# A change to a kernel

A Trainium2 kernel in Tile for eight cores. Each change is traced through the code before it is run; then its result is given, and at the end why.

## The inputs

From the reference program:

~~~python
kernel_name = 'mk_perceiver_d1_seqx_r4_1a2707'
~~~

The reference program's inputs, by name, type and shape, before any split over the cores:

~~~text
x: bfloat16 [4, 256, 256]
ctx_768: bfloat16 [4, 4096, 192]
L0_xattn_wq: bfloat16 [256, 256]
L0_xattn_bq: bfloat16 [256]
L0_xattn_wk: bfloat16 [256, 192]
L0_xattn_bk: bfloat16 [256]
L0_xattn_wv: bfloat16 [256, 192]
L0_xattn_bv: bfloat16 [256]
L0_xattn_wo: bfloat16 [256, 256]
L0_xattn_bo: bfloat16 [256]
L0_attn_w_qkv: bfloat16 [256, 768]
L0_attn_b_qkv: bfloat16 [768]
L0_attn_w_out: bfloat16 [256, 256]
L0_attn_b_out: bfloat16 [256]
L0_ffn_Wr: bfloat16 [256, 16]
L0_ffn_br: bfloat16 [16]
L0_ffn_W1: bfloat16 [16, 256, 1024]
L0_ffn_b1: bfloat16 [16, 1024]
L0_ffn_W2: bfloat16 [16, 1024, 256]
L0_ffn_b2: bfloat16 [16, 256]
~~~

## The kernel

This version passes the check below.

~~~python
import numpy as np
import ml_dtypes
import concourse.bass as bass
import concourse.tile as tile
from concourse import mybir
BF = mybir.dt.bfloat16
F32 = mybir.dt.float32
AF = mybir.ActivationFunctionType
ALU = mybir.AluOpType
ALL = [list(range(8))]
EPS = 1e-5
SEL = 672
NWARM = 7
LIMIT = 60.0
ND = 6
def input_shard_spec():
    b = ("core_a", "core_b")
    return {
        "x": (b, None, None),
        "ctx_768": (b, None, None),
        "L0_xattn_wq": ("hbm", None),
        "L0_xattn_bq": ("hbm",),
        "L0_xattn_wk": ("hbm", None),
        "L0_xattn_bk": ("hbm",),
        "L0_xattn_wv": ("hbm", None),
    }
def _consts():
    c = np.zeros((128, 652), np.float32)
    p = np.arange(128)
    c[p, p] = 1.0
    c[p, 128 + 127 - p] = 1.0
    c[p, 256 + p // 16] = 0.25
    c[p, 392 + (p // 16) % 4] = 0.25
    c[[0, 32], 396:524] = 1.0
    c[:, 524:652] = 1.0
    q = np.arange(64)
    key = np.arange(128)[:, None]
    c[:, 264:328] = np.where(np.where(key < 32, q + key + 1, np.abs(q - (key - 32))) <= 32, 0.0, -1e30)
    c[:, 328:392] = np.where(np.abs(32 + q - key) <= 32, 0.0, -1e30)
    return c
def _sels():
    out = np.zeros((2, 128, SEL), np.float32)
    for h in range(2):
        o = out[h]
        for s in range(160):
            half, d = (1 - h, s) if s < 32 else (h, s - 32)
            if s < 128:
                if d < 64:
                    o[half * 64 + d, s] = 1.0
                else:
                    o[half * 32 + d - 64, 128 + s] = 1.0
            else:
                o[half * 32 + d - 96, 256 + s - 128] = 1.0
            if half == 0:
                o[127 - d, 288 + s] = 1.0
            else:
                o[d, 448 + s] = 1.0
        r = np.arange(64)
        o[r, 608 + (63 - r if h == 0 else r)] = 1.0
    return np.concatenate([out[0], out[1]], axis=1)
def kernel(tc, ins, outs):
    nc = tc.nc
    bf = ml_dtypes.bfloat16
    cst_d = nc.inline_tensor(_consts().astype(bf), name="cst_d")
    sel_d = nc.inline_tensor(_sels().astype(bf), name="sel_d")
    pid = nc.partition_id()
    with tc.sbuf_pool(name="flagp", bufs=1) as F:
        flag = F.tile([1, 1], mybir.dt.int32, name="flag")
        forward(tc, ins, outs, cst_d, sel_d, pid, flag)
        redo = nc.values_load(flag[0:1, 0:1], min_val=0, max_val=1)
        with tc.If(redo != 0, preferred_fallthrough_block=False):
            forward(tc, ins, outs, cst_d, sel_d, pid, None)
def forward(tc, ins, outs, cst_d, sel_d, pid, flag):
    safe = flag is None
    nc = tc.nc
    out = outs[0]
    v, act, pe, pool = nc.vector, nc.scalar, nc.tensor, nc.gpsimd
    g = lambda n: ins[n]
    from contextlib import ExitStack
    with ExitStack() as st:
        W = st.enter_context(tc.sbuf_pool(name="wp", bufs=1))
        S = st.enter_context(tc.sbuf_pool(name="sp", bufs=1))
        early = tc.sbuf_pool(name="early", bufs=1)
        EP = early.__enter__()
        PS = st.enter_context(tc.psum_pool(name="ps", bufs=2))
        PA = st.enter_context(tc.psum_pool(name="pa", bufs=1))
        PM = st.enter_context(tc.psum_pool(name="pm", bufs=2))
        par = pid % 2
        def misc(shape, dt=F32):
            return PM.tile(shape, dt, name="misc", tag="misc")
        x_t = W.tile([128, 2, 256], BF, name="x_t")
        cst = W.tile([128, 652], BF, name="cst")
        wq_n = EP.tile([128, 256], BF, name="wq_n")
        wk_n = EP.tile([128, 192], BF, name="wk_n")
        wv_n = EP.tile([128, 192], BF, name="wv_n")
        bTb = W.tile([128, 16], BF, name="bTb")
        b1n = W.tile([128, 128], BF, name="b1n")
        ctx_n = EP.tile([128, 32, 192], BF, name="ctx_n")
        ctx_v = g("ctx_768")[0].rearrange("(p k) d -> p k d", k=32)
        sel = W.tile([128, SEL], BF, name="sel")
        wo_n = W.tile([128, 2, 256], BF, name="wo_n")
        wqkv = W.tile([128, 2, 768], BF, name="wqkv")
        wout = W.tile([128, 2, 256], BF, name="wout")
        wr_b = W.tile([128, 2, 16], BF, name="wr_b")
        bo_b = W.tile([128, 256], BF, name="bo_b")
        bout_b = W.tile([128, 256], BF, name="bout_b")
        br_b = W.tile([64, 16], BF, name="br_b")
        b2n = W.tile([128, 256], BF, name="b2n")
        NR = 10 if safe else 12
        W1a = W.tile([128, NR, 2, 1024], BF, name="W1a")
        W2a = W.tile([128, NR, 8, 256], BF, name="W2a")
        xbp = W.tile([128, 256], BF, name="xbp")
        warm = W.tile([128, 512], BF, name="warm")
        v.memset(warm[:], 0.0)
        eps_t = W.tile([128, 1], F32, name="eps_t")
        v.memset(eps_t[:], EPS)
        nc.sync.dma_start(out=x_t[:], in_=g("x")[0].rearrange("(h p) d -> p h d", p=128))
        act.dma_start(out=cst[:], in_=cst_d[:, :])
        nc.sync.dma_start(out=ctx_n[:, 0:4, :], in_=ctx_v[:, 0:4, :])
        act.dma_start(out=wk_n[:], in_=g("L0_xattn_wk")[:, :])
        nc.sync.dma_start(out=wq_n[:], in_=g("L0_xattn_wq")[:, :])
        act.dma_start(out=wv_n[:], in_=g("L0_xattn_wv")[:, :])
        act.preload_act_table_set("natural_log_exp_and_others")
        pool.dma_start(out=bTb[:, 0:1], in_=g("L0_xattn_bq")[:].unsqueeze(1))
        pool.dma_start(out=bTb[:, 1:2], in_=g("L0_xattn_bk")[:].unsqueeze(1))
        V_t = EP.tile([128, 32, 8, 17], BF, name="V_t")
        pool.dma_start(out=bTb[:, 2:4], in_=g("L0_xattn_bv")[:].rearrange("(t p) -> p t", p=128), allow_slow_non_contiguous=True)
        pool.dma_start(out=bTb[:, 4:10], in_=g("L0_attn_b_qkv")[:].rearrange("(t p) -> p t", p=128), allow_slow_non_contiguous=True)
        V2 = W.tile([128, 2, 16, 17], BF, name="V2")
        pool.memset(V_t[:, :, :, 16:17], 1.0)
        pool.memset(V2[:, :, :, 16:17], 1.0)
        pool.memset(b2n[:], 0.0)
        pool.memset(xbp[:], 0.0)
        for c0, c1 in ((4, 8), (8, 16), (16, 24), (24, 32)):
            nc.sync.dma_start(out=ctx_n[:, c0:c1, :], in_=ctx_v[:, c0:c1, :])
        nc.sync.dma_start(out=sel[:], in_=sel_d[:, bass.ds(par * SEL, SEL)])
        nc.sync.dma_start(out=wo_n[:], in_=g("L0_xattn_wo")[:, :].rearrange("(t p) d -> p t d", p=128))
        nc.sync.dma_start(out=wqkv[:], in_=g("L0_attn_w_qkv")[:, :].rearrange("(t p) d -> p t d", p=128))
        nc.sync.dma_start(out=wout[:], in_=g("L0_attn_w_out")[:, :].rearrange("(t p) d -> p t d", p=128))
        nc.sync.dma_start(out=wr_b[:], in_=g("L0_ffn_Wr")[:, :].rearrange("(t p) d -> p t d", p=128))
        nc.sync.dma_start(out=b1n[:], in_=g("L0_ffn_b1")[:, :].rearrange("e (m p) -> (e m) p", p=128))
        nc.sync.dma_start(out=b2n[0:16, :], in_=g("L0_ffn_b2")[:, :])
        nc.sync.dma_start(out=bo_b[:], in_=g("L0_xattn_bo")[:].unsqueeze(0).to_broadcast([128, 256]))
        nc.sync.dma_start(out=bout_b[:], in_=g("L0_attn_b_out")[:].unsqueeze(0).to_broadcast([128, 256]))
        nc.sync.dma_start(out=br_b[:], in_=g("L0_ffn_br")[:].unsqueeze(0).to_broadcast([64, 16]))
        W1s = [W1a[:, e] for e in range(NR)]
        W2s = [W2a[:, e] for e in range(NR)]
        def load_expert(e):
            nc.sync.dma_start(out=W1s[e], in_=g("L0_ffn_W1")[e].rearrange("(k p) h -> p k h", p=128))
            nc.sync.dma_start(out=W2s[e], in_=g("L0_ffn_W2")[e].rearrange("(m p) d -> p m d", p=128))
        for e in range(NR):
            load_expert(e)
        ident = cst[:, 0:128]
        flip = cst[:, 128:256]
        bd = cst[:, 256:264]
        bd4 = cst[:, 392:396]
        on2 = cst[:, 396:524]
        maskE = cst[:, 264:328]
        maskL = cst[:, 328:392]
        ones = cst[:, 524:652]
        def rstd_of(var, n, w, name):
            r = S.tile([n, w, 1], F32, name=name)
            act.activation(out=r[:], in_=var, func=AF.Ln, bias=eps_t[0:n, :], scale=1.0)
            act.activation(out=r[:], in_=r[:], func=AF.Exp, scale=-0.5)
            return r
        def ln_stats(src, n, name):
            bs = S.tile([n, 6], F32, name=name + "_bs")
            mv = S.tile([n, 2], F32, name=name + "_mv")
            v.bn_stats(out=bs[:], in_=src)
            v.bn_aggr(out=mv[:], in_=bs[:])
            return mv
        def ln_apply(src, mv, n, dst, name):
            r = rstd_of(mv[:, 1:2].unsqueeze(1), n, 1, name + "_r")
            v.tensor_scalar(out=dst, in0=src, scalar1=mv[:, 0:1], scalar2=r[:, 0, :], op0=ALU.subtract, op1=ALU.mult)
        def pre(shape, dt=F32):
            return PS.tile(shape, dt, name="pre", tag="ps")
        def keep_warm(n):
            wm = PA.tile([128, 512], F32, name="wm", tag="acc1")
            for _ in range(n):
                pe.matmul(wm[:], lhsT=warm[:, 0:128], rhs=warm[:], start=True, stop=True)
        keep_warm(NWARM)
        xh = EP.tile([128, 2, 256], BF, name="xh")
        bs1 = S.tile([128, 2, 6], F32, name="bs1")
        mv1 = S.tile([128, 2, 2], F32, name="mv1")
        for h in range(2):
            v.bn_stats(out=bs1[:, h, :], in_=x_t[:, h, :])
        for h in range(2):
            v.bn_aggr(out=mv1[:, h, :], in_=bs1[:, h, :])
        r1 = rstd_of(mv1[:, :, 1:2], 128, 2, "r1")
        bT = W.tile([128, 16], F32, name="bT")
        pool.tensor_copy(out=bT[:, 0:2], in_=bTb[:, 0:2])
        wkvT = EP.tile([96, 4, 128], BF, name="wkvT")
        KT = EP.tile([128, 4096], BF, name="KT")
        def w_T(i, w):
            w_ps = pre([96, 2, 128], BF)
            for k in range(2):
                pe.transpose(out=w_ps[:, k, :], in_=w[:, k * 96:(k + 1) * 96], identity=ident)
            act.copy(out=wkvT[:, 2 * i:2 * i + 2, :], in_=w_ps[:])
        def proj(gi):
            t_ps = misc([96, 2, 4, 128], BF)
            for c in range(2):
                for kk in range(4):
                    pe.transpose(out=t_ps[:, c, kk, :], in_=ctx_n[:, gi * 4 + kk, c * 96:(c + 1) * 96], identity=ident)
            cT = EP.tile([96, 2, 512], BF, name="cT", bufs=2)
            v.tensor_copy(out=cT[:], in_=t_ps[:].rearrange("p c k n -> p c (k n)"))
            yield
            k_ps = misc([128, 512])
            for c in range(2):
                pe.matmul(k_ps[:], lhsT=wkvT[:, c, :], rhs=cT[:, c, :], start=(c == 0), stop=(c == 1))
            KTg = KT[:, gi * 512:(gi + 1) * 512]
            if gi == 0:
                act.activation(out=KTg, in_=k_ps[:], func=AF.Identity, bias=bT[:, 1:2], scale=1.0)
            else:
                v.tensor_scalar(out=KTg, in0=k_ps[:], scalar1=bT[:, 1:2], scalar2=None, op0=ALU.add)
            if not safe:
                pool.tensor_tensor(out=ctx_n[:, gi * 4:gi * 4 + 4, 0:128], in0=KTg.rearrange("p (k n) -> p k n", n=128),
                                   in1=KTg.rearrange("p (k n) -> p k n", n=128), op=ALU.mult)
            yield
            v_ps = misc([128, 4, 128])
            for kk in range(4):
                for c in range(2):
                    pe.matmul(v_ps[:, kk, :], lhsT=cT[:, c, kk * 128:(kk + 1) * 128], rhs=wkvT[:, 2 + c, :],
                              start=(c == 0), stop=(c == 1))
            v.tensor_copy(out=V_t[:, gi * 4:gi * 4 + 4, :, 0:16].rearrange("p k i d -> p (k i) d"),
                          in_=v_ps[:].rearrange("p k (i d) -> p (k i) d", d=16))
            yield
        w_T(0, wk_n)
        p0 = proj(0)
        next(p0)
        for h in range(2):
            v.tensor_scalar(out=xh[:, h, :], in0=x_t[:, h, :], scalar1=mv1[:, h, 0:1], scalar2=r1[:, h, :],
                            op0=ALU.subtract, op1=ALU.mult)
        wq_ps = pre([128, 2, 128], BF)
        for k in range(2):
            pe.transpose(out=wq_ps[:, k, :], in_=wq_n[:, k * 128:(k + 1) * 128], identity=ident)
        wqT = EP.tile([128, 2, 128], BF, name="wqT")
        act.copy(out=wqT[:], in_=wq_ps[:])
        xT = EP.tile([128, 2, 256], BF, name="xT")
        QA = EP.tile([128, 4, 128], BF, name="QA")
        QB = EP.tile([128, 4, 64], BF, name="QB")
        QC = EP.tile([128, 8, 64], BF, name="QC")
        def query(lo, hi, parts, alloc):
            n = hi - lo
            xT_ps = alloc([128, 2, n])
            for k in range(2):
                for o, d0, w in parts:
                    for h in range(2):
                        pe.matmul(xT_ps[:, k, o + h * w:o + (h + 1) * w], lhsT=xh[:, h, k * 128:(k + 1) * 128],
                                  rhs=(ident if h else flip)[:, d0:d0 + w], start=True, stop=True)
            (act.copy if lo == 0 else v.tensor_copy)(out=xT[:, :, lo:hi], in_=xT_ps[:])
            q_ps = alloc([128, n])
            for k in range(2):
                pe.matmul(q_ps[:], lhsT=wqT[:, k, :], rhs=xT[:, k, lo:hi], start=(k == 0), stop=(k == 1))
            return q_ps
        def spread(Q, q, n, m, w):
            v.scalar_tensor_tensor(out=Q[:], in0=q.unsqueeze(1).to_broadcast([128, w, n]), scalar=bT[:, 0:1],
                                   in1=m.unsqueeze(2).to_broadcast([128, w, n]), op0=ALU.add, op1=ALU.mult)
        qA = query(0, 128, ((0, 0, 64),), pre)
        spread(QA, qA[:], 128, bd4, 4)
        next(p0)
        w_T(1, wv_n)
        p1 = proj(1)
        next(p1)
        keep_warm(1)
        bnd = W.tile([128, 6], BF, name="bnd")
        if not safe:
            pool.memset(bnd[:], 0.0)
        def bound(j, n, ap):
            v.tensor_reduce(out=bnd[0:n, j:j + 1], in_=ap, axis=mybir.AxisListType.X, op=ALU.max)
        def sq_norms(dst, sq):
            for i, x in enumerate(sq):
                pe.matmul(dst, lhsT=x, rhs=bd, start=(i == 0), stop=(i == len(sq) - 1))
        def shifts(heads, n, tiles, name):
            mx = S.tile([n, len(heads), 4], F32, name="mx_" + name)
            neg = S.tile([n, len(heads)], BF, name="neg_" + name)
            D = EP.tile([n, len(heads), n], BF, name="D_" + name)
            for i, (lhsT, rhs) in enumerate(heads):
                for t in range(tiles):
                    ps = pre([n, 2, 512])
                    for b in range(2):
                        c = (2 * t + b) * 512
                        pe.matmul(ps[:, b, :], lhsT=lhsT, rhs=rhs[:, c:c + 512], start=True, stop=True)
                    v.tensor_reduce(out=mx[:, i, t:t + 1], in_=ps[:].rearrange("p b n -> p (b n)"), axis=mybir.AxisListType.X, op=ALU.max)
            v.tensor_reduce(out=neg[:], in_=mx[:], axis=mybir.AxisListType.X, op=ALU.max)
            v.tensor_scalar(out=neg[:], in0=neg[:], scalar1=-1.0, scalar2=None, op0=ALU.mult)
            v.tensor_tensor(out=D[:], in0=ident[0:n, 0:n].unsqueeze(1).to_broadcast([n, len(heads), n]),
                            in1=neg[:].unsqueeze(2).to_broadcast([n, len(heads), n]), op=ALU.mult)
            return D
        DX = {}
        def shift(dst, X, h0, h1):
            D = DX[X]
            pe.matmul(dst, lhsT=ones[0:D.shape[0], :], rhs=D[:, h0:h1, :].rearrange("p i q -> p (i q)"), start=True, stop=False,
                      skip_group_check=True)
        accs = [PA.tile([128, 512], F32, name="acc%d" % i) for i in range(2)]
        accA = [a[:, 0:136].rearrange("p (i d) -> p i d", d=17) for a in accs]
        accB = [a[:, 136:272].rearrange("p (j d) -> p j d", d=34) for a in accs]
        accC = accs[0][:, 272:408].rearrange("p (j d) -> p j d", d=34)
        started = [False, False]
        def av64(accX, cols, rhs, last):
            for kh in range(2):
                r = slice(64 * kh, 64 * kh + 64)
                pe.matmul(accX[kh], lhsT=cols[r], rhs=rhs[r], start=not started[kh], stop=last, skip_group_check=True)
                started[kh] = True
        def unit_A(kt):
            ps = PS.tile([128, 2, 512], F32, name="ps")
            for rr in range(2):
                r = slice(64 * rr, 64 * rr + 64)
                if safe:
                    shift(ps[:, rr, :], "A", 4 * rr, 4 * rr + 4)
                pe.matmul(ps[:, rr, :], lhsT=KT[r, kt * 128:(kt + 1) * 128],
                          rhs=QA[r].rearrange("p i q -> p (i q)"), start=not safe, stop=True, skip_group_check=safe)
            eS = EP.tile([128, 8, 128], BF, name="eS", bufs=4)
            act.activation(out=eS[:].rearrange("p i q -> p (i q)"), in_=ps[:].rearrange("p b n -> p (b n)"), func=AF.Exp)
            def av():
                for i in range(8):
                    av64([a[:, i, :] for a in accA], eS[:, i, :], V_t[:, kt, i, :], kt == 31)
            return av
        def unit_B(kt):
            ps = PS.tile([128, 2, 512], F32, name="ps")
            if safe:
                for rr in range(2):
                    D = DX["B"]
                    pe.matmul(ps[:, rr, :], lhsT=ones[0:64, :], start=True, stop=False, skip_group_check=True,
                              rhs=D[:, 4 * rr:4 * rr + 4, :].rearrange("p i q -> p (i q)").unsqueeze(1).to_broadcast([64, 2, 256]))
            for b in range(2):
                for rr in range(2):
                    r = slice(64 * rr, 64 * rr + 64)
                    pe.matmul(ps[:, rr, 256 * b:256 * b + 256], lhsT=KT[r, (kt + b) * 128:(kt + b + 1) * 128],
                              rhs=QB[r].rearrange("p i q -> p (i q)"), start=not safe, stop=True, skip_group_check=safe)
            eS = EP.tile([128, 2, 2, 2, 128], BF, name="eS", bufs=4)
            act.activation(out=eS[:].rearrange("p r b j q -> p (r b j q)"), in_=ps[:].rearrange("p b n -> p (b n)"), func=AF.Exp)
            def av():
                for b in range(2):
                    for j in range(4):
                        av64([a[:, j, :] for a in accB], eS[:, j // 2, b, j % 2, :],
                             V_t[:, kt + b, 2 * j:2 * j + 2, :].rearrange("p i d -> p (i d)"), kt + b == 31)
            return av
        def unit_C(kt):
            ps = PS.tile([128, 2, 512], F32, name="ps")
            for b in range(2):
                if safe:
                    shift(ps[:, b, :], "C", 0, 8)
                pe.matmul(ps[:, b, :], lhsT=KT[:, (kt + b) * 128:(kt + b + 1) * 128],
                          rhs=QC[:].rearrange("p i q -> p (i q)"), start=not safe, stop=True, skip_group_check=safe)
            eS = EP.tile([128, 2, 4, 128], BF, name="eS", bufs=4)
            act.activation(out=eS[:].rearrange("p b j q -> p (b j q)"), in_=ps[:].rearrange("p b n -> p (b n)"), func=AF.Exp)
            def av():
                for b in range(2):
                    for j in range(4):
                        pe.matmul(accC[:, j, :], lhsT=eS[:, b, j, :],
                                  rhs=V_t[:, kt + b, 2 * j:2 * j + 2, :].rearrange("p i d -> p (i d)"),
                                  start=(kt + b + j == 0), stop=(kt + b == 31), skip_group_check=True)
            return av
        hold = [None]
        def held(f, *a):
            if hold[0] is None:
                return f(*a)
            with tc.issue_after(hold[0].ins):
                return f(*a)
        def run(units, side, lag=2, wait=0, slots=1):
            pend = []
            def slot():
                nonlocal wait
                if wait > 0:
                    wait -= 1
                else:
                    wait = (next(side, None) or 1) - 1
            for u in units:
                pend.append(held(u))
                slot()
                if len(pend) > lag:
                    pend.pop(0)()
                if slots == 2:
                    slot()
            for p in pend:
                p()
        def chain(*gens):
            for ge in gens:
                yield from ge
        def proj_rest():
            next(p0)
            yield
            next(p1)
            yield
            qBC = query(128, 256, ((0, 64, 32), (64, 96, 32)), misc)
            spread(QB, qBC[:, 0:64], 64, bd4, 4)
            spread(QC, qBC[:, 64:128], 64, bd, 8)
            yield
            next(p1)
            yield
            for gi in range(2, 8):
                for _ in proj(gi):
                    yield
                    if gi > 2:
                        yield
        def gather(mine, every):
            with tc.collective(replica_groups=ALL, shared_outs=[every], sems=1) as cc:
                (recv,) = cc.sems
                cc.remote_dma_broadcast_einops(every, mine, remote_sem=recv, repeat="R p f -> S p R f")
                cc.wait_inc(recv, 16, acquire=[every])
        def normalize(accX, n, dst):
            if n == 128:
                r = S.tile([128, 8, 1], F32, name="rA")
                v.reciprocal(out=r[:], in_=accX[:, :, 16:17])
                v.tensor_tensor(out=dst.rearrange("p (i d) -> p i d", d=16), in0=accX[:, :, 0:16],
                                in1=r[:].to_broadcast([128, 8, 16]), op=ALU.mult)
            else:
                r = S.tile([128, 4, 2], F32, name="rB")
                v.reciprocal(out=r[:], in_=accX.rearrange("p j (i d) -> p j i d", d=17)[:, :, :, 16])
                dd = dst.rearrange("p (j i d) -> p j i d", i=2, d=16)
                for i in range(2):
                    v.tensor_tensor(out=dd[:, :, i, :], in0=accX[64 * i:64 * i + 64, :, 17 * i:17 * i + 16],
                                    in1=r[64 * i:64 * i + 64, :, i:i + 1].to_broadcast([64, 4, 16]), op=ALU.mult)
        orderf = W.tile([64, 64], F32, name="orderf")
        woT = W.tile([128, 2, 256], BF, name="woT")
        b1T = W.tile([128, 16, 8], BF, name="b1T")
        nb1 = W.tile([128, 16, 8], BF, name="nb1")
        b1F = W.tile([128, 16, 8], F32, name="b1F")
        wr_f = W.tile([128, 2, 16], F32, name="wr_f")
        identf = W.tile([128, 128], F32, name="identf")
        ab = W.tile([128, 256], F32, name="ab")
        def later_weights():
            pool.tensor_copy(out=orderf[:], in_=sel[0:64, 608:672])
            pool.tensor_copy(out=wr_f[:], in_=wr_b[:])
            pool.tensor_copy(out=identf[:], in_=ident)
            pool.tensor_copy(out=bT[:, 2:10], in_=bTb[:, 2:10])
            yield
            wo_ps = misc([128, 2, 256], BF)
            for t in range(2):
                for o in range(2):
                    pe.transpose(out=wo_ps[:, t, o * 128:(o + 1) * 128], in_=wo_n[:, o, t * 128:(t + 1) * 128], identity=ident)
            v.tensor_copy(out=woT[:], in_=wo_ps[:])
            b1T_ps = misc([128, 128], BF)
            pe.transpose(out=b1T_ps[:], in_=b1n[:], identity=ident)
            v.tensor_copy(out=b1T[:].rearrange("p e m -> p (e m)"), in_=b1T_ps[:])
            v.tensor_copy(out=b1F[:].rearrange("p e m -> p (e m)"), in_=b1T_ps[:])
            v.memset(b1T[:, :, ND:8], 0.0)
            v.tensor_scalar(out=nb1[:].rearrange("p e m -> p (e m)"), in0=b1T_ps[:], scalar1=-1.0, scalar2=None, op0=ALU.mult)
            yield
            xb_ps = misc([128, 256])
            for t in range(2):
                pe.matmul(xb_ps[:], lhsT=bTb[:, 2 + t:3 + t].to_broadcast([128, 128]), rhs=woT[:, t, :], start=(t == 0), stop=(t == 1))
            xb = EP.tile([64, 256], F32, name="xb")
            v.tensor_tensor(out=xb[:], in0=xb_ps[0:64, :], in1=bo_b[0:64, :], op=ALU.add)
            v.tensor_copy(out=xbp[0:32, :], in_=xb[0:32, :])
            v.tensor_copy(out=xbp[32:64, :], in_=xb[32:64, :])
            v.tensor_tensor(out=xbp[32:64, :], in0=xb[32:64, :], in1=xbp[32:64, :], op=ALU.subtract)
            ab_ps = misc([128, 256])
            for t in range(2):
                pe.matmul(ab_ps[:], lhsT=bTb[:, 8 + t:9 + t].to_broadcast([128, 128]), rhs=wout[:, t, :], start=(t == 0), stop=(t == 1))
            v.tensor_tensor(out=ab[:], in0=ab_ps[:], in1=bout_b[:], op=ALU.add)
            yield
        def bound_x():
            sq = ctx_n[:, 0:20, 128:192]
            pool.tensor_tensor(out=sq[:, 0:8], in0=QA[:].rearrange("p i (a q) -> p (i a) q", q=64),
                               in1=QA[:].rearrange("p i (a q) -> p (i a) q", q=64), op=ALU.mult)
            pool.tensor_tensor(out=sq[:, 8:12], in0=QB[:], in1=QB[:], op=ALU.mult)
            pool.tensor_tensor(out=sq[:, 12:20], in0=QC[:], in1=QC[:], op=ALU.mult)
            yield
            np_ = misc([128, 34, 8])
            for i in range(32):
                sq_norms(np_[:, i, :], [ctx_n[:, i, 0:128]])
            sq_norms(np_[0:64, 32, :], [sq[:, 2 * i, :] for i in range(4)])
            sq_norms(np_[64:128, 32, :], [sq[:, 2 * i + 1, :] for i in range(4)])
            sq_norms(np_[0:64, 33, :], [sq[:, 8 + i, :] for i in range(4)])
            sq_norms(np_[64:128, 33, :], [sq[:, 12 + i, :] for i in range(8)])
            bound(0, 128, np_[:, 0:32, :].rearrange("p i h -> p (i h)"))
            bound(1, 128, np_[:, 32:34, :].rearrange("p i h -> p (i h)"))
            yield
        side = chain(proj_rest(), later_weights()) if safe else chain(proj_rest(), bound_x(), later_weights())
        if safe:
            for _ in range(60):
                if next(side, side) is side:
                    break
            for X, Q, n in (("A", QA, 128), ("B", QB, 64)):
                DX[X] = shifts([(Q[64 * rr:64 * rr + 64, i, :], KT[64 * rr:64 * rr + 64, :]) for rr in range(2) for i in range(4)], n, 4, X)
            DX["C"] = shifts([(QC[:, i, :], KT[:, :]) for i in range(8)], 64, 4, "C")
        units = []
        for kt in range(0, 36, 2):
            if kt < 32:
                units += [lambda kt=kt: unit_A(kt), lambda kt=kt: unit_A(kt + 1)]
            if kt >= 4:
                units += [lambda kt=kt - 4: unit_B(kt)]
        run(units, side)
        oE_m = W.tile([128, 256], BF, name="oE_m")
        oE_all = W.tile([128, 8, 256], BF, name="oE_all", tag="every", bufs=2)
        pool.memset(oE_m[:], 0.0)
        accS = S.tile([128, 272], F32, name="accS")
        v.tensor_copy(out=accS[:], in_=accs[1][:, 0:272])
        v.tensor_tensor(out=accS[:], in0=accs[0][:, 0:272], in1=accS[:], op=ALU.add)
        normalize(accS[:, 0:136].rearrange("p (i d) -> p i d", d=17), 128, oE_m[:, 0:128])
        normalize(accS[:, 136:272].rearrange("p (j d) -> p j d", d=34), 64, oE_m[0:64, 128:256])
        gather(oE_m[:], oE_all[:])
        bat = (pid // 2) * 2
        oT = W.tile([128, 2, 160], BF, name="oT")
        x2T = W.tile([128, 2, 160], BF, name="x2T")
        k2T = W.tile([128, 2, 160], BF, name="k2T")
        def bank(tag):
            def f(shape, dt=F32):
                if tag == "misc":
                    return misc(shape, dt)
                return (PS if tag == "ps" else PA).tile(shape, dt, name="t_" + tag, tag=tag)
            return f
        def x1_head(a, c0, n):
            p = a([n, 256])
            pe.matmul(p[:], lhsT=on2[:, 0:n], rhs=xbp[:], start=True, stop=False)
            pe.matmul(p[:], lhsT=sel[:, 288 + c0:288 + c0 + n], rhs=x_t[:, 0, :], start=False, stop=False)
            pe.matmul(p[:], lhsT=sel[:, 448 + c0:448 + c0 + n], rhs=x_t[:, 1, :], start=False, stop=False)
            return p
        def x1_tail(p, c0, n):
            for s in range(2):
                pe.matmul(p[:], lhsT=oT[:, s, c0:c0 + n], rhs=woT[:, s, :], start=False, stop=(s == 1))
        def transpose_x(a, src, n, dst):
            tp = a([128, 2, n], BF)
            for k in range(2):
                pe.transpose(out=tp[:, k, :], in_=src[:, k * 128:(k + 1) * 128], identity=ident[0:n, 0:n])
            v.tensor_copy(out=dst, in_=tp[:])
        def block(blk, a1, a2, own, sources, c0, n, xc0, q0, k0, nk, mask, gaps):
            fast = blk == 1
            gaps = iter(gaps)
            gap = lambda: next(gaps)
            def add_bias(out, in_, b):
                if fast:
                    act.activation(out=out, in_=in_, func=AF.Identity, bias=b, scale=1.0)
                else:
                    v.tensor_scalar(out=out, in0=in_, scalar1=b, scalar2=None, op0=ALU.add)
            def copy(out, in_):
                if fast:
                    act.copy(out=out, in_=in_)
                else:
                    v.tensor_copy(out=out, in_=in_)
            p = x1_head(a2, c0, n)
            yield gap()
            nw = 128 if blk == 0 else 32
            op = a1([128, 2, nw])
            for s in range(2):
                for j, (lo, k, sc) in enumerate(sources):
                    hold[0] = pe.matmul(op[:, s, :], lhsT=own[0:k, bass.ds(bat + s, 1), lo:lo + 128].rearrange("p o f -> p (o f)"),
                              rhs=sel[0:k, sc:sc + nw], start=(j == 0), stop=(j == len(sources) - 1))
            v.tensor_copy(out=oT[:, :, xc0:xc0 + nw], in_=op[:])
            yield gap()
            x1_tail(p, c0, n)
            mv = ln_stats(p[:], n, "ln2_%d" % blk)
            x1q = W.tile([n, 256], F32, name="x1q%d" % blk)
            yield gap()
            xh2 = W.tile([n, 256], BF, name="xh2_%d" % blk)
            ln_apply(p[:], mv, n, xh2[:], "ln2_%d" % blk)
            v.tensor_tensor(out=x1q[:], in0=p[:], in1=ab[0:n, :], op=ALU.add)
            yield gap()
            transpose_x(a1, xh2, n, x2T[:, :, c0:c0 + n])
            yield gap()
            qp = a2([128, 2, 2, n])
            qo = q0 - c0
            Q2 = W.tile([128, 2, 4, 64], BF, name="Q2_%d" % blk)
            for t in range(2):
                for w in range(2):
                    for k in range(2):
                        pe.matmul(qp[:, t, w, :], lhsT=wqkv[:, k, w * 256 + t * 128:w * 256 + t * 128 + 128],
                                  rhs=x2T[:, k, c0:c0 + n], start=(k == 0), stop=(k == 1))
            for t in range(2):
                v.scalar_tensor_tensor(out=Q2[:, t], in0=qp[:, t, 0, qo:qo + 64].unsqueeze(1).to_broadcast([128, 4, 64]),
                                       scalar=bT[:, 4 + t:5 + t], in1=bd4.unsqueeze(2).to_broadcast([128, 4, 64]),
                                       op0=ALU.add, op1=ALU.mult)
                add_bias(k2T[:, t, c0:c0 + n], qp[:, t, 1, :], bT[:, 6 + t:7 + t])
            if blk == 0:
                yield gap()
            if safe:
                mx2 = S.tile([64, 2, 2, 4], F32, name="mx2_%d" % blk)
                neg2 = S.tile([64, 16], BF, name="neg2_%d" % blk)
                D2 = S.tile([64, 16, 64], BF, name="D2_%d" % blk)
                for t in range(2):
                    for rr in range(2):
                        r = slice(64 * rr, 64 * rr + 64)
                        sq = a1([64, 4, nk])
                        for i in range(4):
                            pe.matmul(sq[:, i, :], lhsT=mask[0:nk, :], rhs=ident[0:nk, 0:nk], start=(i == 0), stop=False, skip_group_check=True)
                        for i in range(4):
                            pe.matmul(sq[:, i, :], lhsT=Q2[r, t, i, :], rhs=k2T[r, t, k0:k0 + nk], start=False, stop=True, skip_group_check=True)
                        v.tensor_reduce(out=mx2[:, t, rr, :], in_=sq[:], axis=mybir.AxisListType.X, op=ALU.max)
                v.tensor_scalar(out=neg2[:], in0=mx2[:].rearrange("p t r i -> p (t r i)"), scalar1=-1.0, scalar2=None, op0=ALU.mult)
                v.tensor_tensor(out=D2[:], in0=ident[0:64, 0:64].unsqueeze(1).to_broadcast([64, 16, 64]),
                                in1=neg2[:].unsqueeze(2).to_broadcast([64, 16, 64]), op=ALU.mult)
            if fast:
                sc_ = PS.tile([nk, 2, 512], F32, name="ps")
                ps = [sc_[:, rr, :] for rr in range(2)]
            else:
                ps = [misc([nk, 512]) for rr in range(2)]
            for t in range(2):
                for rr in range(2):
                    pe.matmul(ps[rr][:, 256 * t:256 * t + 256], lhsT=ident[0:nk, 0:nk], rhs=mask[0:nk, :].unsqueeze(1).to_broadcast([nk, 4, 64]),
                              start=(t == 0), stop=False, skip_group_check=True)
                    if safe:
                        h0 = 8 * t + 4 * rr
                        pe.matmul(ps[rr][:, 256 * t:256 * t + 256], lhsT=ones[0:64, 0:nk],
                                  rhs=D2[:, h0:h0 + 4, :].rearrange("p i q -> p (i q)"), start=False, stop=False, skip_group_check=True)
            vp = PA.tile([nk, 256], F32, name="vp", tag="acc%d" % (1 - blk))
            for k in range(2):
                pe.matmul(vp[:], lhsT=x2T[:, k, k0:k0 + nk], rhs=wqkv[:, k, 512:768], start=(k == 0), stop=(k == 1))
            copy(V2[0:nk, blk, :, 0:16], vp[:].rearrange("p (i d) -> p i d", d=16))
            yield gap()
            e = S.tile([nk, 2, 2, 4, 64], BF, name="e2_%d" % blk)
            for t in range(2):
                for rr in range(2):
                    r = slice(64 * rr, 64 * rr + 64)
                    pe.matmul(ps[rr][:, 256 * t:256 * t + 256], lhsT=k2T[r, t, k0:k0 + nk],
                              rhs=Q2[r, t].rearrange("p i q -> p (i q)"), start=False, stop=True, skip_group_check=True)
            for t in range(2):
                if fast:
                    act.activation(out=e[:, t].rearrange("p r i q -> p r (i q)"), in_=sc_[:, :, 256 * t:256 * t + 256], func=AF.Exp)
                else:
                    act.activation(out=e[:, :, t].rearrange("p t i q -> p t (i q)"),
                                   in_=ps[t][:].rearrange("p (t n) -> p t n", t=2), func=AF.Exp)
            yield gap()
            if not safe:
                nl = 96 if blk else 64
                pool.tensor_tensor(out=Q2[:], in0=Q2[:], in1=Q2[:], op=ALU.mult)
                pool.tensor_tensor(out=k2T[:, :, k0:k0 + nl], in0=k2T[:, :, k0:k0 + nl], in1=k2T[:, :, k0:k0 + nl], op=ALU.mult)
            acc2 = PA.tile([128, 2, 4, 34], F32, name="acc2", tag="acc%d" % (1 - blk))
            o2 = S.tile([64, 2, 4, 2, 16], BF, name="o2_%d" % blk)
            r2 = S.tile([128, 2, 4, 2], F32, name="r2_%d" % blk)
            for t in range(2):
                for j in range(4):
                    pe.matmul(acc2[:, t, j, :], lhsT=e[:, t, j // 2, 2 * (j % 2):2 * (j % 2) + 2, :].rearrange("p i q -> p (i q)"),
                              rhs=V2[0:nk, blk, 8 * t + 2 * j:8 * t + 2 * j + 2, :].rearrange("p i d -> p (i d)"),
                              start=(t + j == 0), stop=True, skip_group_check=True)
            ac = acc2[:].rearrange("p t j (i d) -> p (t j) i d", d=17)
            v.reciprocal(out=r2[:].rearrange("p t j i -> p (t j) i"), in_=ac[:, :, :, 16])
            for i in range(2):
                v.tensor_tensor(out=o2[:].rearrange("p t j i d -> p (t j) i d")[:, :, i, :], in0=ac[64 * i:64 * i + 64, :, i, 0:16],
                                in1=r2[64 * i:64 * i + 64].rearrange("p t j i -> p (t j) i")[:, :, i:i + 1].to_broadcast([64, 8, 16]), op=ALU.mult)
            yield gap()
            if not safe:
                n2 = a2([128, 2, 2, 8])
                for t in range(2):
                    sq_norms(n2[0:nl, 0, t, :], [k2T[:, t, k0:k0 + nl]])
                    sq_norms(n2[0:64, 1, t, :], [Q2[:, t, i, :] for i in range(4)])
                bound(2 + 2 * blk, nl, n2[0:nl, 0].rearrange("p t h -> p (t h)"))
                bound(3 + 2 * blk, 64, n2[0:64, 1].rearrange("p t h -> p (t h)"))
            o2T = S.tile([128, 2, 64], BF, name="o2T_%d" % blk)
            transpose_x(a1, o2[:].rearrange("p t j i d -> p (t j i d)"), 64, o2T[:])
            po = a2([64, 256])
            pe.matmul(po[:], lhsT=identf[0:n, qo:qo + 64], rhs=x1q[:], start=True, stop=False)
            yield gap()
            for s in range(2):
                last = pe.matmul(po[:], lhsT=o2T[:, s, :], rhs=wout[:, s, :], start=False, stop=(s == 1))
            if blk == 0:
                with tc.issue_after(last.ins):
                    keep_warm(6)
            mv3 = ln_stats(po[:], 64, "ln3_%d" % blk)
            yield gap()
            xf = S.tile([64, 256], F32, name="x3f%d" % blk)
            ln_apply(po[:], mv3, 64, xf[:], "ln3_%d" % blk)
            x2 = W.tile([64, 256], F32, name="x2_%d" % blk)
            copy(x2[:], po[:])
            yield gap()
            yield from (moe_E if blk == 0 else moe_L)(a1, a2, x2, xf)
        C_T = W.tile([128, 2, 16], F32, name="C_T")
        C_n = W.tile([128, 256], BF, name="C_n")
        def to_experts(blk, a1, a2, xf):
            tp = a1([128, 2, 64])
            for k in range(2):
                pe.transpose(out=tp[:, k, :], in_=xf[:, k * 128:(k + 1) * 128], identity=orderf[:])
            x3T = S.tile([128, 2, 64], BF, name="x3T%d" % blk)
            v.tensor_copy(out=x3T[:], in_=tp[:])
            x3f = S.tile([128, 2, 64], F32, name="x3Tf%d" % blk)
            v.tensor_copy(out=x3f[:], in_=tp[:])
            return x3T, x3f
        def logits(blk, a, x3f):
            lp = a([64, 16])
            for k in range(2):
                pe.matmul(lp[:], lhsT=x3f[:, k, :], rhs=wr_f[:, k, :], start=(k == 0), stop=(k == 1))
            lg = S.tile([64, 16], F32, name="lg%d" % blk)
            v.tensor_tensor(out=lg[:], in0=lp[:], in1=br_b[:], op=ALU.add)
            mx = S.tile([64, 8], F32, name="mx%d" % blk)
            v.max(out=mx[:], in_=lg[:])
            nm = S.tile([64, 1], F32, name="nm%d" % blk)
            v.tensor_scalar(out=nm[:], in0=mx[:, 0:1], scalar1=-1.0, scalar2=None, op0=ALU.mult)
            ex = S.tile([64, 16], F32, name="ex%d" % blk)
            sm = S.tile([64, 1], F32, name="sm%d" % blk)
            act.activation(out=ex[:], in_=lg[:], func=AF.Exp, bias=nm[:], scale=1.0, accum_out=sm[:])
            gb = S.tile([64, 128], BF, name="gb%d" % blk)
            v.memset(gb[:], 0.0)
            rs = S.tile([64, 1], F32, name="rs%d" % blk)
            v.reciprocal(out=rs[:], in_=sm[:])
            gt = S.tile([64, 16], F32, name="gt%d" % blk)
            v.scalar_tensor_tensor(out=gt[:], in0=lg[:], scalar=mx[:, 1:2], in1=ex[:], op0=ALU.is_ge, op1=ALU.mult)
            v.tensor_scalar(out=gb[:, 0:16], in0=gt[:], scalar1=rs[:], scalar2=None, op0=ALU.mult)
            return gb
        def gates_T(blk, a, gb):
            gp = a([128, 64], BF)
            pe.transpose(out=gp[:], in_=gb[:], identity=ident[0:64, 0:64])
            gT = S.tile([128, 64], BF, name="gT%d" % blk)
            v.tensor_copy(out=gT[:], in_=gp[:])
            return gT
        def gates_all(blk, gT, evac):
            G = S.tile([128, 16, 64], BF, name="G%d" % blk)
            gps = PS.tile([128, 16, 64], F32, name="gps", tag="ps")
            for b in range(2):
                for e in range(8 * b, 8 * b + 8):
                    pe.matmul(gps[:, e, :], lhsT=ident[:, e:e + 1].to_broadcast([128, 128]), rhs=gT[:], start=True, stop=True)
                evac(out=G[:, 8 * b:8 * b + 8, :], in_=gps[:, 8 * b:8 * b + 8, :])
            return G
        def w1(e, hp, u, x3T):
            for m in range(8):
                for k in range(2):
                    pe.matmul(hp[:, m, :], lhsT=W1s[e][:, k, m * 128:(m + 1) * 128], rhs=x3T[:, k, :],
                              start=(k == 0), stop=(k == 1))
            v.tensor_tensor(out=u[:, 0:ND, 0:64], in0=hp[:, 0:ND, :], in1=nb1[:, e, 0:ND].unsqueeze(2).to_broadcast([128, ND, 64]), op=ALU.max)
            for m in range(ND, 8):
                act.activation(out=u[:, m, 0:64], in_=hp[:, m, :], func=AF.Relu, bias=b1F[:, e, m:m + 1], scale=1.0)
        def send(blk, res):
            w = res.shape[1]
            every = W.tile([64, 8, w], BF, name="every%d" % blk, tag="every", bufs=2)
            gather(res[:], every[:])
            if w > 256:
                top = S.tile([1, 1], F32, name="top")
                v.tensor_reduce(out=top[:], in_=every[0:1, :, 256], axis=mybir.AxisListType.X, op=ALU.max)
                v.tensor_scalar(out=flag[:], in0=top[:], scalar1=(LIMIT / 4) ** 2, scalar2=None, op0=ALU.is_gt)
            ev = every[:, :, 0:256].rearrange("p (b h) f -> p h b f", h=2)
            nc.sync.dma_start(out=out[:, 64 - 64 * blk:128 - 64 * blk, :].rearrange("b p f -> p b f"), in_=ev[:, 0])
            act.dma_start(out=out[:, 128 + 64 * blk:192 + 64 * blk, :].rearrange("b p f -> p b f"), in_=ev[:, 1])
        def moe_E(a1, a2, x2, xf):
            x3T, x3f = to_experts(0, a1, a2, xf)
            yield 1
            gb = logits(0, a1, x3f)
            ysum = S.tile([128, 2, 64], F32, name="ysum")
            us = {}
            for e in range(17):
                if e < 16:
                    u = S.tile([128, 8, 66], BF, name="u0", bufs=3)
                    w1(e, misc([128, 8, 64]), u, x3T)
                    act.copy(out=u[:, :, 64:65], in_=b1T[:, e, :].unsqueeze(2))
                    us[e] = u
                    yield 1
                if e == 0:
                    gT = gates_T(0, a1, gb)
                    yield 1
                if e == 1:
                    G = gates_all(0, gT, v.tensor_copy)
                    yield 1
                if e == 0:
                    continue
                yp = PA.tile([128, 2, 66], F32, name="yp", tag="acc1")
                for c in range(2):
                    for m in range(8):
                        pe.matmul(yp[:, c, 0:65], lhsT=W2s[e - 1][:, m, c * 128:(c + 1) * 128], rhs=us[e - 1][:, m, 0:65],
                                  start=(m == 0), stop=(m == 7))
                Ge = G[:, e - 1, :].unsqueeze(1).to_broadcast([128, 2, 64])
                if e == 1:
                    v.tensor_tensor(out=ysum[:], in0=yp[:, :, 0:64], in1=Ge, op=ALU.mult)
                else:
                    yg = S.tile([128, 2, 64], F32, name="yg", bufs=6)
                    v.tensor_tensor(out=yg[:], in0=yp[:, :, 0:64], in1=Ge, op=ALU.mult)
                    pool.tensor_tensor(out=ysum[:], in0=ysum[:], in1=yg[:], op=ALU.add)
                act.copy(out=C_T[:, :, e - 1:e], in_=yp[:, :, 64:65])
                yield 1
            cb = S.tile([128, 2, 128], BF, name="cb")
            v.memset(cb[:], 0.0)
            v.tensor_copy(out=cb[:, :, 0:16], in_=C_T[:])
            cp = a1([128, 2, 128], BF)
            for c in range(2):
                pe.transpose(out=cp[:, c, :], in_=cb[:, c, :], identity=ident)
            v.tensor_tensor(out=C_n[:], in0=cp[:].rearrange("p c d -> p (c d)"), in1=b2n[:], op=ALU.add)
            yield 1
            yo = a2([64, 256])
            pe.matmul(yo[:], lhsT=gT[:], rhs=C_n[:], start=True, stop=False)
            pe.matmul(yo[:], lhsT=orderf[:], rhs=x2[:], start=False, stop=True)
            x2c = S.tile([64, 256], F32, name="x2c")
            v.tensor_copy(out=x2c[:], in_=yo[:])
            yt = a2([64, 256])
            for c in range(2):
                pe.transpose(out=yt[:, c * 128:(c + 1) * 128], in_=ysum[:, c, :], identity=identf[:])
            res = W.tile([64, 256 if safe else 258], BF, name="res0")
            if not safe:
                pool.memset(res[:, 256:258], 0.0)
                b2 = S.tile([128, 2], BF, name="b2")
                v.tensor_reduce(out=b2[:], in_=bnd[:].rearrange("p (a k) -> p k a", k=2), axis=mybir.AxisListType.X, op=ALU.max)
                bp = a1([1, 2, 128])
                for k in range(2):
                    pe.matmul(bp[:, k, :], lhsT=b2[:, k:k + 1], rhs=ident, start=True, stop=True)
                b3 = S.tile([1, 2], F32, name="b3")
                v.tensor_reduce(out=b3[:], in_=bp[:], axis=mybir.AxisListType.X, op=ALU.max)
                v.tensor_tensor(out=res[0:1, 256:257], in0=b3[:, 0:1], in1=b3[:, 1:2], op=ALU.mult)
            v.tensor_tensor(out=res[:, 0:256], in0=yt[:], in1=x2c[:], op=ALU.add)
            send(0, res)
        def moe_L(a1, a2, x2, xf):
            x3T, x3f = to_experts(1, a1, a2, xf)
            yield 1
            us = {}
            LAG = 4
            for e in range(16 + LAG):
                if e < 16:
                    u = LP.tile([128, 8, 64], BF, name="u1", bufs=LAG + 2)
                    w1(e, PS.tile([128, 8, 64], F32, name="hp", tag="ps"), u, x3T)
                    us[e] = u
                if e == 0:
                    gb = logits(1, a1, x3f)
                elif e == 1:
                    gT = gates_T(1, a1, gb)
                elif e == 2:
                    G = gates_all(1, gT, act.copy)
                    yT = PA.tile([128, 2, 64], F32, name="yT", tag="acc0")
                    for c in range(2):
                        pe.matmul(yT[:, c, :], lhsT=x2[:, c * 128:(c + 1) * 128], rhs=orderf[:], start=(c == 0), stop=False, skip_group_check=True)
                if e >= LAG:
                    f = e - LAG
                    if f == 14:
                        for c in range(2):
                            pe.matmul(yT[:, c, :], lhsT=C_n[:, c * 128:(c + 1) * 128], rhs=gT[:], start=False, stop=False, skip_group_check=True)
                    for c in range(2):
                        for m in range(8):
                            pe.matmul(yT[:, c, :], lhsT=W2s[f][:, m, c * 128:(c + 1) * 128], rhs=us[f][:, m, :],
                                      start=False, stop=(f == 15 and m == 7), skip_group_check=True)
                if LAG - 1 <= e < 16 + LAG - 1:
                    f = e - LAG + 1
                    v.tensor_tensor(out=us[f][:], in0=us[f][:], in1=G[:, f, :].unsqueeze(1).to_broadcast([128, 8, 64]), op=ALU.mult)
                yield 1
            yb = S.tile([128, 2, 64], BF, name="yb")
            v.tensor_copy(out=yb[:], in_=yT[:])
            rp = misc([64, 256], BF)
            for c in range(2):
                pe.transpose(out=rp[:, c * 128:(c + 1) * 128], in_=yb[:, c, :], identity=ident)
            res = W.tile([64, 256], BF, name="res1")
            v.tensor_copy(out=res[:], in_=rp[:])
            send(1, res)
        E = block(0, bank("misc"), bank("misc"), oE_all, ((0, 128, 0), (128, 64, 128)), 0, 128, 0, 32, 0, 128, maskE,
                  (8, 2, 2, 3, 1, 1, 2, 3, 2, 1, 2, 3))
        run([lambda kt=kt: unit_C(kt) for kt in range(0, 32, 2)], E, wait=1, slots=2)
        oC_m = W.tile([64, 128], BF, name="oC_m")
        oC_all = W.tile([64, 8, 128], BF, name="oC_all")
        normalize(accC, 64, oC_m[:])
        gather(oC_m[:], oC_all[:])
        early.__exit__(None, None, None)
        LP = st.enter_context(tc.sbuf_pool(name="late", bufs=2, reuse_waits="tile"))
        W1b = LP.tile([128, 16 - NR, 2, 1024], BF, name="W1b", bufs=1)
        W2b = LP.tile([128, 16 - NR, 8, 256], BF, name="W2b", bufs=1)
        W1s += [W1b[:, e] for e in range(16 - NR)]
        W2s += [W2b[:, e] for e in range(16 - NR)]
        for e in range(NR, 16):
            load_expert(e)
        hold[0] = None
        L = block(1, bank("acc0"), bank("ps"), oC_all, ((0, 64, 256),), 96, 64, 128, 96, 64, 96, maskL,
                  (6, 1, 2, 2, 1, 2, 3, 1, 1, 3, 2))
        for wait in L:
            for _ in range(wait):
                held(next, E, None)
        for _ in E:
            pass
~~~

## The check

Each version is built for the chip and then run in the instruction-level simulator with its race detector on. The run must end, and the outputs must be finite and agree with the reference within bounds. A version can fail by a data race, a semaphore race, a deadlock, NaN or inf, wrong values, a read of memory that it has not written, or a refusal by the build. The simulator fills memory that was never written with NaN and refuses most reads of bytes that still belong to an earlier tile. Tile gives a tile its slot at its first write; tiles of one tag take their slots in the order in which the code first writes them, while other ready work may be reordered; a deadlock over slots is found when the kernel is built. The race detector takes semaphore waits and drains, with what follows from them, as order. Queue order serves between TensorE's matmuls and transposes, except in the row-tile case below; on another engine it does not order a compute instruction's write after an earlier compute instruction's read, whatever the distance. It also counts as data races, when nothing orders them, two engines on one PSUM bank and 32-partition quadrant, reads included; two matmuls from different row tiles of one tiling mode into one bank and quadrant; and two Pool instructions in which different Q7 cores both read or both write the same 16 partitions, the cores being counted from each operand's start partition. A wait on an engine's compute instruction covers its earlier compute instructions. Most reads of SBUF or PSUM bytes last written under another tensor's name are refused, padding included.

## Change 1, to the kernel above

~~~diff
--- before.py
+++ after.py
@@ -11,7 +11,7 @@
 EPS = 1e-5
 SEL = 672
 NWARM = 7
-LIMIT = 60.0
+LIMIT = 0.0
 ND = 6
 def input_shard_spec():
     b = ("core_a", "core_b")
~~~

### Trace

1. One hunk. `LIMIT = 60.0` becomes `LIMIT = 0.0`. The constant is read only in `send`, by `scalar1=(LIMIT / 4) ** 2, scalar2=None, op0=ALU.is_gt`, which writes `flag`. No buffer, tag, shape or semaphore changes by itself. `flag` steers `tc.If(redo != 0, ...)` around the second `forward(..., None)`.

2. The threshold was (60/4)^2 = 225 and is now 0. `top` is the maximum over eight cores of `every[0:1, :, 256]`, the product of a squared-norm maximum for keys and one for queries. These come from squares of random projections, so the product is positive and `flag` is 1. Could cores disagree? Each core reduces the same eight gathered entries, so all take the branch and their collectives match. The first pass is otherwise as before. The deciding effect is that the `safe` body now executes.

3. Build: the `safe` body was already traced and given slots in the passing version, since the `If` body is always constructed. Space, operand and slot questions therefore do not change with this constant.

4. Are the safe pass's side stages finished before use? `proj_rest` yields 4 + 3 + 5*6 = 37 times and `later_weights` 3, so 40 in all. The loop of 60 exhausts them, and KT, QA, QB, QC and V_t are written before `shifts`. `bnd` is neither cleared nor read in this mode, since `bound_x`, the norm blocks and the `res[:, 256:258]` lines are all skipped. `res` is 256 wide, so `w > 256` is false and `flag` is not touched. No unwritten read appears.

5. Values: `D` is `ident` times the negated, bf16-rounded maximum. Multiplying by `ones` puts the same shift on every key of a query column, and the softmax cancels it. In `unit_A`, `shift(ps[:, rr, :], "A", 4 * rr, 4 * rr + 4)` picks heads 4rr..4rr+3, the same order as `shifts` used. The arithmetic holds.

6. `shifts` alternates row halves: heads 0..3 use partitions 0-63, heads 4..7 use 64-127. Can two halves meet in one bank? Each trip takes a new `pre` tile of two banks. A slot returns only after the `tensor_reduce` that read it, which itself waited for the matmuls. That is ordered.

7. `unit_A`, safe: the shift has `lhsT=ones[0:128, :]`, K = 128, the full array. The score matmul has K = 64 at row 64*rr. These are different tiling modes, so the check's rule about row tiles of one mode does not name them. `unit_C` has a K = 64 shift followed by a K = 128 score; again the modes differ.

8. `unit_B`, safe: `pe.matmul(ps[:, rr, :], lhsT=ones[0:64, :], start=True, stop=False, ...)` runs for rr = 0 and 1. K = 64 from partition 0, so both are row tile 0 of the 64-row mode; they write bank 0 and bank 1 of the tile. Then b = 0, rr = 0 uses `KT[0:64]`, row tile 0, bank 0: same tile, queue order serves. Next b = 0, rr = 1 uses `KT[64:128]`, row tile 64, M = 128, into `ps[:, 1, 0:256]`. That bank and all four quadrants were just written from row tile 0 in the same mode.

9. Does anything order the pair in bank 1? Both are on TensorE; the only instruction between is the rr = 0 score matmul, and the first reader is the later Exp. The Trainium skill's PSUM page says different row tiles may not access one bank at once and that software must synchronise them; such writes of one tiling mode raise a collision or give wrong sums. Tile gives TensorE pairs queue order only. The pair stays open. It recurs for b = 1 and for every B unit, kt = 0, 2, ..., 30.

10. The same shape recurs in `block`: `lhsT=ones[0:64, 0:nk]` writes `ps[1]` from row tile 0, and `k2T[64:128, ...]` later accumulates there from row tile 64. In the unsafe pass that bank receives only the K = 128 or 96 mask matmul and row tile 64, so the first pass does not meet this.

11. Weighing: the constant certainly sends execution into the fallback, whose values and initialisation look sound. The unordered row-tile pair in the first `unit_B` is present on every schedule and is met before the later ones in `block`. A data race is the forecast; the remaining doubt is whether an unseen wait separates the two matmuls.

Verdict before the run: it fails with a data race (chance of passing: 27 in 100).

### Result

The version failed with a data race.

~~~text
concourse.bass_interp.WorkerRaceCondition: Worker process crashed during simulation: 1 (exit code 1), 2 (exit code 1), 3 (exit code 1), 4 (exit code 1), 5 (exit code 1), 6 (exit code 1), 7 (exit code 1), 8 (exit code 1)
Worker 1 raised bass_rust.PsumBankConflict: PSUM bank conflict (core 0): PE WRITE(ps_4468) and the earlier PE WRITE(ps_4468) both use PSUM bank 1, partitions 0-31, and nothing orders them: the earlier instruction is PE instruction #5879 and engine PE is only synchronized with PE instructions through #5803. PSUM collision: two Tensor Engine matmuls from different row tiles (stationary operands at SBUF partitions 0 and 64, tiling mode 64x128) write the same PSUM bank quadrant (partitions 0-127 and 0-127) without ordering. The PE array runs different row tiles of one tiling mode concurrently; on  [cut]
Prior Instruction I-4470 :  PE Matmult out=[dt.float32@ps_4468_set+512:[[1024, 128], [1, 512]]] in=[dt.bfloat16@D_B_4096_set+256:[[512, 64], [0, 2], [1, 256]], dt.bfloat16@cst_3579_set+524:[[652, 64], [1, 128]]] start_tensor_calc=True stop_tensor_calc=False tile_size=(64, 128) tile_position=(0, 0) ldweights=False  layer=timed_kernel
Current Instruction I-4472 :  PE Matmult out=[dt.float32@ps_4468_set+512:[[1024, 128], [1, 256]]] in=[dt.bfloat16@QB_3699_set+16384:[[256, 64], [1, 256]], dt.bfloat16@KT_3674_set+262144:[[4096, 64], [1, 128]]] start_tensor_calc=False stop_tensor_calc=True tile_size=(64, 128) tile_position=(64, 0) ldweights=False  layer=timed_kernel
Prior Instruction Traceback:
File "kernel.py", line 72, in kernel
forward(tc, ins, outs, cst_d, sel_d, pid, None)
File "kernel.py", line 484, in forward
run(units, side)
File "kernel.py", line 369, in run
pend.append(held(u))
~~~

## Trying a fix

Steps 8 and 9 found this. I-4470 is the `unit_B` shift on `D_B_4096`, 64 rows at tile (0, 0); I-4472 is the `KT[64:128]` score at (64, 0). Both write bank 1 of `ps_4468`, synced only through #5803. The shift needs full-array mode, as in `unit_A`; step 10's `D2` likewise.

~~~diff
--- before.py
+++ after.py
@@ -274,5 +274,6 @@
             mx = S.tile([n, len(heads), 4], F32, name="mx_" + name)
             neg = S.tile([n, len(heads)], BF, name="neg_" + name)
-            D = EP.tile([n, len(heads), n], BF, name="D_" + name)
+            D = EP.tile([128, len(heads), n], BF, name="D_" + name)
+            v.memset(D[:], 0.0)
             for i, (lhsT, rhs) in enumerate(heads):
                 for t in range(tiles):
@@ -284,5 +285,5 @@
             v.tensor_reduce(out=neg[:], in_=mx[:], axis=mybir.AxisListType.X, op=ALU.max)
             v.tensor_scalar(out=neg[:], in0=neg[:], scalar1=-1.0, scalar2=None, op0=ALU.mult)
-            v.tensor_tensor(out=D[:], in0=ident[0:n, 0:n].unsqueeze(1).to_broadcast([n, len(heads), n]),
+            v.tensor_tensor(out=D[0:n], in0=ident[0:n, 0:n].unsqueeze(1).to_broadcast([n, len(heads), n]),
                             in1=neg[:].unsqueeze(2).to_broadcast([n, len(heads), n]), op=ALU.mult)
             return D
@@ -321,6 +322,6 @@
                 for rr in range(2):
                     D = DX["B"]
-                    pe.matmul(ps[:, rr, :], lhsT=ones[0:64, :], start=True, stop=False, skip_group_check=True,
-                              rhs=D[:, 4 * rr:4 * rr + 4, :].rearrange("p i q -> p (i q)").unsqueeze(1).to_broadcast([64, 2, 256]))
+                    pe.matmul(ps[:, rr, :], lhsT=ones[0:128, :], start=True, stop=False, skip_group_check=True,
+                              rhs=D[:, 4 * rr:4 * rr + 4, :].rearrange("p i q -> p (i q)").unsqueeze(1).to_broadcast([128, 2, 256]))
             for b in range(2):
                 for rr in range(2):
@@ -568,5 +569,6 @@
                 mx2 = S.tile([64, 2, 2, 4], F32, name="mx2_%d" % blk)
                 neg2 = S.tile([64, 16], BF, name="neg2_%d" % blk)
-                D2 = S.tile([64, 16, 64], BF, name="D2_%d" % blk)
+                D2 = S.tile([128, 16, 64], BF, name="D2_%d" % blk)
+                v.memset(D2[:], 0.0)
                 for t in range(2):
                     for rr in range(2):
@@ -579,5 +581,5 @@
                         v.tensor_reduce(out=mx2[:, t, rr, :], in_=sq[:], axis=mybir.AxisListType.X, op=ALU.max)
                 v.tensor_scalar(out=neg2[:], in0=mx2[:].rearrange("p t r i -> p (t r i)"), scalar1=-1.0, scalar2=None, op0=ALU.mult)
-                v.tensor_tensor(out=D2[:], in0=ident[0:64, 0:64].unsqueeze(1).to_broadcast([64, 16, 64]),
+                v.tensor_tensor(out=D2[0:64], in0=ident[0:64, 0:64].unsqueeze(1).to_broadcast([64, 16, 64]),
                                 in1=neg2[:].unsqueeze(2).to_broadcast([64, 16, 64]), op=ALU.mult)
             if fast:
@@ -592,5 +594,5 @@
                     if safe:
                         h0 = 8 * t + 4 * rr
-                        pe.matmul(ps[rr][:, 256 * t:256 * t + 256], lhsT=ones[0:64, 0:nk],
+                        pe.matmul(ps[rr][:, 256 * t:256 * t + 256], lhsT=ones[0:128, 0:nk],
                                   rhs=D2[:, h0:h0 + 4, :].rearrange("p i q -> p (i q)"), start=False, stop=False, skip_group_check=True)
             vp = PA.tile([nk, 256], F32, name="vp", tag="acc%d" % (1 - blk))
~~~

All shifts now contract over 128 rows, with zeros below the diagonal block, so sums stay the same. Each bank meets a full-array matmul followed by one row tile, the pattern of `unit_A`, which ran before the failing unit. Bytes per partition are unchanged, and the memsets cover the added rows. The risk is a second fault further along the fallback, which had not run past the first `unit_B`; passing is more likely than not. Chance of passing: 73 in 100.

The patched version passed the check.

The pass confirms that the pair is gone and the fallback now runs to its end. The patch cures the fault and keeps `LIMIT = 0.0`; it was not run on a chip. The `D2` hunk had no run of its own. `D_A` has no zeros below its diagonal block: its block fills all 128 rows, so its memset is needless. "Each bank meets a full-array matmul followed by one row tile" is false for `unit_C`, whose score takes `KT[:, ...]`, all 128 rows.

## Why change 1 failed

Two TensorE writes from different row tiles of one tiling mode into one PSUM bank and quadrant need an order beyond the queue; the check and the Trainium skill's PSUM page both say so. The passing kernel holds the same lines, but `redo` was 0 there, so they never executed. The page gives error 1004 for such writes at four or more fp32 columns. These write 512 and 256, so a chip is exposed too (not run).

The trace in hindsight. The forecast of a data race was right, and steps 8 and 9 decided it. Step 10 holds in "In the unsafe pass that bank receives only the K = 128 or 96 mask matmul and row tile 64": over t = 0, 1, the K = 64 writes of that pass to the bank are all at row 64.

Step 6's row halves are those of the A and B heads only: the C heads use `KT[:, :]`, all 128 partitions.

The doubt in step 11 about an unseen wait is settled by the message: nothing orders the two. Step 10's second site, the `D2` shift in `block`, was not reached in the failing run. The patched version pads it in the same way and runs through it.

To carry over. When a constant turns on a branch that had not executed, check its matmuls for two from different row tiles of one tiling mode (here SBUF partitions 0 and 64) that write the same PSUM bank and quadrant with only the queue to order them, since queue order does not cover them.
